# A change to a kernel

A Trainium2 kernel in raw Bass. Each change is traced through the code before it is run; then its result is given, and at the end why.

## The inputs

From the reference program:

~~~python
kernel_name = 'mk_gnn_resnorm_d4_gnn_r32_dc1c43'
~~~

The reference program's inputs, by name, type and shape:

~~~text
x: float32 [3125, 32]
src: int32 [53125]
dst: int32 [53125]
edge_attr_2: float32 [53125, 2]
L0_gnn_W_gat: float32 [32, 128]
L0_gnn_attn_l: float32 [4, 32]
L0_gnn_attn_r: float32 [4, 32]
L0_gnn_W_ih: float32 [96, 128]
L0_gnn_W_hh: float32 [96, 32]
L0_gnn_b_ih: float32 [96]
L0_gnn_b_hh: float32 [96]
L1_gnn_lambda_max: float32 [1]
L1_gnn_cheb_W: float32 [96, 32]
L1_gnn_cheb_b: float32 [32]
L1_gnn_src_W: float32 [32, 32]
L1_gnn_src_b: float32 [32]
L1_gnn_dst_W: float32 [32, 32]
L1_gnn_dst_b: float32 [32]
L1_gnn_attn: float32 [1, 32]
L2_gnn_weight: float32 [4, 4, 32, 32]
L3_gnn_beta: float32 [1]
~~~

## The kernel

This version passes the check below. Parts that the changes do not touch are left out, as marked.

~~~python
from contextlib import ExitStack
import concourse.bass as bass
from concourse import mybir
F32 = mybir.dt.float32
# ... lines 5 to 10 stand in the diff
BIG = 1.0e30
TINY = 1.0e-30
# ... lines 13 to 15 left out
class Count:
    def __init__(self, n=0):
        self.n = n
        self.reg = None
        self.per = 0
    def up(self, k=1):
        self.n += k
        return self.at()
    def at(self, ahead=0):
        if self.reg is None:
            return self.n + ahead
        return self.reg * self.per + (self.n + ahead)
    def enter(self, reg, per):
        self.reg, self.per, self.first = reg, per, self.n
    def leave(self, turns):
        assert self.n - self.first == self.per, (self.n - self.first, self.per)
        self.n = self.first + self.per * turns
        self.reg = None
def gnn_kernel(nc, x, src, dst, edge_attr, W_gat, attn_l, attn_r, W_ih, W_hh, b_ih, b_hh,
               lambda_max, cheb_W, cheb_b, src_W, src_b, dst_W, dst_b, attn, weight, beta, out):
    N, D = x.shape
    E = src.shape[0]
    H = attn_l.shape[0]
    P = 128
    NP = 125
    J = N // NP
    T = E // NP
    L = 25
    CH = T // L
    TURNS = (CH - 5) // 2
    HG = D + 1
    C0 = H * HG + H
    C1 = HG + 1
# ... lines 49 to 51 left out
    CELLS = KU - 1
# ... lines 53 to 59 left out
    GROUPS = [range(g, min(g + GT, J)) for g in range(0, J, GT)]
    last = len(GROUPS) - 1
    SPLINE_ORDER = [("transpose", 0), ("product", 0), ("transpose", 1)] + \
        [step for g in range(2, last + 1) for step in (("transpose", g), ("product", g - 1))] + [("product", last)]
    MID = N // 2
    assert MID <= 2048
    BANK = 512
    LS = 5
# ... lines 68 to 77 stand in the diff
            return ctx.enter_context(nc.sbuf_tensor(name, shape, dt))
        def sem(name):
            return ctx.enter_context(nc.semaphore(name))
# ... lines 81 to 96 left out
        dst_i = sb("dst_i", [NP, T], I32)
        fence = sb("fence", [P, 2])
# ... lines 99 to 106 stand in the diff
        no_carry_pq = sb("no_carry_pq", [NP, NP])
        ends = sb("ends", [NP, 4])
        node_i = sb("node_i", [P, J], I32)
        node_f = sb("node_f", [NP, J])
# ... lines 111 to 120 left out
        rows = sb("rows", [P, 2, L * W0])
        scan = sb("scan", [P, 2, L * C0])
        edges_d = sb("edges_d", [P, T * D])
# ... lines 124 to 128 left out
        prod = sb("prod", [NP, L, D])
        local = sb("local", [P, C0])
        mended = sb("mended", [P, C0])
# ... lines 132 to 148 stand in the diff
        src_f = sb("src_f", [NP, T])
# ... lines 150 to 159 stand in the diff
        w_lr = sb("w_lr", [D, 2 * H])
# ... lines 161 to 172 left out
        ps = ctx.enter_context(nc.psum_tensor("ps", [P, 8, 512], F32))
        consts_made = sem("consts_made")
        cleared = sem("cleared")
# ... lines 176 to 181 left out
        vec_done = sem("vec_done")
# ... lines 183 to 193 left out
        table_stored = sem("table_stored")
# ... lines 195 to 203 left out
        srcT_made = sem("srcT_made")
        srcT_turned = sem("srcT_turned")
        srcT_ready = sem("srcT_ready")
# ... lines 207 to 217 stand in the diff
        rows_used = sem("rows_used")
# ... lines 219 to 237 left out
        def chunks(eng, counts, step, between=None):
            before = [c.n for c, per in counts]
            step(0, 0, 0)
            step(1, 1, L)
            if between:
                between()
            counts = [(c, c.n - n if per is None else per) for (c, per), n in zip(counts, before)]
            with eng.Fori(0, TURNS) as turn:
                for c, per in counts:
                    c.enter(turn, per)
                step(2, 0, turn * (2 * L) + 2 * L)
                step(3, 1, turn * (2 * L) + 3 * L)
            for c, per in counts:
                c.leave(TURNS)
            for k in range(CH - 3, CH):
                step(k, k % 2, k * L)
        PASSES = {
# ... lines 255 to 257 left out
            "gatv2": (tab_fsrc_dram, D, scan1_dram, C1, 1),
            "agnn": (tab_x3_dram, HG, scan1_dram, C1, 1),
        }
# ... lines 261 to 288 stand in the diff
            z = [free[:, b * C * L:(b + 1) * C * L].rearrange("p (c t) -> p c t", t=L) for b in range(2)]
            return z, free[:, 2 * C * L:3 * C * L].rearrange("p (c t) -> p c t", t=L), C
        staged = edges_d[0:NP, 0:2 * LS * YROW].rearrange("p (b j c) -> p b j c", b=2, j=LS)
        slots = edges_d[:, 0:SLOTS * LS * CORNERS * D].rearrange("p (s c) -> p s c", s=SLOTS)
        at = 2 * LS * YROW
# ... lines 294 to 303 left out
        hots = [lay(scan[:, :, :].rearrange("p b c -> p (b c)"), 0, 4) + lay(bigT[:, :], 0, 1),
                lay(edges_d[:, :], 2 * SLOTS * LS * CORNERS * D, LS)]
# ... lines 306 to 309 left out
        with nc.Block() as block:
            @block.sync
            def _(sp):
# ... lines 313 to 352 left out
                def clear_starts():
# ... lines 354 to 356 left out
                    for a in range(0, T * D, 2 * L * C0):
                        sp.dma_start(flat[:, a:a + 2 * L * C0], whole).then_inc(starts32_cleared, SLOT)
                hots_n = Count()
                def run_pass(name, between=None):
                    table, width, scan_dram, C, heads = PASSES[name]
# ... lines 362 to 371 stand in the diff
                    def step(k, b, t0):
                        if gathered[b].n or k >= 2:
                            sp.wait_ge(rows_in[b], gathered[b].at())
                        sp.dma_start(idx[0:NP, b, :], src_grid[:, bass.ds(t0, L)]).then_inc(idx_in[b], SLOT)
# ... lines 376 to 380 left out
                        if k >= 2:
                            store(b, t0 - 2 * L)
                    def store(b, t0):
                        sp.wait_ge(rows_turned, scanned.up())
# ... lines 385 to 391 stand in the diff
                tabf = tab[:, :, :].rearrange("p j c -> p (j c)")
                scatf = scat[:, :, :].rearrange("p j c -> p (j c)")
                sp.wait_ge(srcT_ready, 1)
                TP = T // 5
                sp.dma_start(srcT_dram.rearrange("(i t) p -> t i p", t=TP),
                             src16[0:TP, 0, 0:5 * NP].rearrange("t (i p) -> t i p", i=5)).then_inc(srcT_stored, SLOT)
# ... lines 398 to 447 left out
            def _(pool):
# ... lines 449 to 453 left out
                tables = Count()
                pool.memset(ones[:, :], 1.0).then_inc(consts_made, 1)
                pool.memset(row_of[:, :], 0).then_inc(consts_made, 1)
                pool.memset(first_i[:, :], 0).then_inc(consts_made, 1)
                pool.memset(end_i[:, :], 0).then_inc(consts_made, 1)
                pool.memset(start_i[:, :], int(SKIP)).then_inc(consts_made, 1)
                pool.memset(mend_get_i[:, :], 0).then_inc(consts_made, 1)
                pool.memset(mend_put_i[:, :], int(SKIP)).then_inc(consts_made, 1)
# ... lines 462 to 468 stand in the diff
                    (before_pq, ALU.is_gt, 0, 1, -1),
                    (shift, ALU.is_equal, 1, 1, -1),
                ]:
                    pool.affine_select(t[:, :], ones[:, :], [[st, P]], op, 0.0, base=base,
# ... lines 473 to 479 stand in the diff
                def gather(o, table, index, s):
                    pool.indirect_dma_start(o, None, table, bass.IndirectOffsetOnAxis(index, 0)).then_inc(s, SLOT)
                def scatter(table, index, rows_, last):
                    pool.indirect_dma_start(table, bass.IndirectOffsetOnAxis(index, 0), rows_, None,
                                            bounds_check=last, oob_is_err=False).then_inc(scattered, SLOT)
# ... lines 485 to 566 left out
            def _(pe):
                operand, group, copied = Count(), Count(), Count()
                def in_groups(product, groups=GROUPS):
                    for tiles in groups:
# ... lines 571 to 573 left out
                        for a, j in enumerate(tiles):
                            ins = product(ps[:, n % 2, :], a, j)
                        ins.then_inc(group_in_psum, 1)
                        group.up()
                def all_copied():
# ... lines 579 to 615 stand in the diff
                    if heads == 0:
                        pe.wait_ge(rows_turned, (ORDER.index(name) + 1) * CH)
                        pe.matmul(ps[0:NP, 6, 0:C], carry_qp[:, :], scan[0:NP, 0, (L - 1) * C:L * C],
# ... lines 619 to 621 left out
                    for h in range(heads):
                        ins = pe.matmul(ps[0:NP, 6, h * NP:(h + 1) * NP], ones[0:NP, 0:NP], diag[:, h, :],
# ... lines 624 to 636 left out
                def sum_into_sources():
                    hot, act_hot, part = Count(), Count(), Count()
                    def turn_of(begin, end):
                        for c in range(SLOTS):
                            pe.wait_ge(parts_ready, part.up())
                            for t in range(LS):
# ... lines 643 to 651 left out
                                ins.then_inc(onehot_used, 1)
# ... lines 653 to 657 left out
                        turn_of(False, False)
# ... lines 659 to 665 stand in the diff
                    .then_inc(pe_for_vec, 1)
                pe.wait_ge(weights_loaded, SLOT * (18 + KU))
                pe.transpose(ps[:, 2, 0:3 * D], w_ih[:, :], ident[0:3 * D, 0:3 * D])
                pe.transpose(ps[:, 2, 3 * D:4 * D], w_gat[:, :], ident[0:D, 0:D])
                pe.transpose(ps[0:D, 3, 0:3 * D], w_hh[:, :], ident[0:3 * D, 0:3 * D]).then_inc(pe_for_vec, 1)
                pe.wait_ge(srcT_made, 1)
# ... lines 672 to 678 stand in the diff
                                                          ident[0:NP, 0:NP]))
# ... lines 680 to 684 left out
                for j in range(J):
                    ins = pe.matmul(ps[0:NP, 3, j * 2 * H:(j + 1) * 2 * H], tile_T(smallT, j)[0:D, :], w_lr[:, :],
# ... lines 687 to 738 left out
            def _(act):
                group, arg, value = Count(), Count(), Count()
                def copy_groups(place, source, func=ACT.Copy, groups=GROUPS):
                    for tiles in groups:
                        bank = ps[:, group.n % 2, :]
# ... lines 744 to 750 left out
                def columns(tiles):
# ... lines 752 to 808 stand in the diff
                        act.wait_ge(scan_stored[b], stored[b].at())
                    stored[b].up(SLOT)
# ... lines 811 to 817 stand in the diff
                        gathered[b].up(SLOT * (L - PE_COLS[name]))
                        apply(ACT.Exp, rw[:, b, :, 0:heads, :])
                        act.wait_ge(act_for_vec, value.at())
                        nc.scalar.activation(
# ... lines 822 to 844 stand in the diff
                        nc.scalar.activation(keep[:, :, 1:L],
# ... lines 846 to 866 stand in the diff
                    copy_groups(lambda tiles: aggn[:, tiles[0]:tiles[-1] + 1, :].rearrange("p j c -> p (j c)"),
                                lambda bank, n: bank[0:NP, 0:n * P], groups=[group_])
                act.wait_ge(group_copied, group.n)
                nc.scalar.activation(aggn[:, :, 0:2 * D], aggn[:, :, 0:2 * D], ACT.Sigmoid).then_inc(act_for_vec, 1)
                value.up()
# ... lines 872 to 879 stand in the diff
                    copy_groups(lambda tiles: smallT[0:D, columns(tiles)], lambda bank, n: bank[0:D, 0:n * NP],
                                ACT.Relu, [group_])
# ... lines 882 to 888 stand in the diff
                    if what == "transpose":
# ... lines 890 to 935 left out
                copy_groups(lambda tiles: work2[:, tiles[0]:tiles[-1] + 1, :],
# ... lines 937 to 943 stand in the diff
            @block.vector
            def _(vec):
                own = Count()
                pe_n, group_n, act_n = Count(), Count(), Count()
                gathered = [Count(), Count()]
                scanned = Count()
# ... lines 950 to 953 left out
                def per_node(slot, js=ALL):
# ... lines 955 to 985 stand in the diff
                vec.tensor_copy(base_f[:, :], base_i[0:NP, :])
                vec.tensor_copy(ends[:, 1:2], dst_i[:, T - 1:T]).then_inc(vec_done, 1)
                settle()
                for i in range(2):
                    ins = vec.tensor_scalar(diag[:, i, :], ident[0:NP, 0:NP], ends[:, i:i + 1], None, ALU.mult)
                ins.then_inc(vec_for_pe, 1)
# ... lines 992 to 1005 left out
                vec.tensor_scalar(per_node(ROW), per_node(CNT), -1.0, 0.0, ALU.add, ALU.max).then_inc(vec_done, 1)
# ... lines 1007 to 1022 stand in the diff
                vec.tensor_copy(w_ihT[:, :], ps[:, 2, 0:3 * D])
                for h in range(H):
                    ins = vec.tensor_copy(w_gatBD[h * D:(h + 1) * D, h * D:(h + 1) * D],
                                          ps[h * D:(h + 1) * D, 2, 3 * D:4 * D])
                ins.then_inc(vec_for_pe, 1)
# ... lines 1028 to 1096 left out
                def fill_edges(width, at):
# ... lines 1098 to 1100 left out
                    for i, (t0, t1) in enumerate(FILLS):
# ... lines 1102 to 1105 left out
                        for c in range(width):
                            ins = vec.tensor_tensor_scan(ed[:, t0:t1, c], same[:, t0:t1], ed[:, t0:t1, c],
                                                         ed[:, t0 - 1, c:c + 1] if i else 0.0, ALU.mult, ALU.add)
                        ins.then_inc(vec_done, 1)
                        settle()
                def begin_pass(name, table_, stores):
# ... lines 1112 to 1118 stand in the diff
                    vec.tensor_tensor(rest, table_, high, ALU.subtract).then_inc(vec_done, 1)
                    settle()
                    vec.tensor_copy(mid, rest).then_inc(vec_done, 1)
                    settle()
                    vec.tensor_tensor(rest, rest, mid, ALU.subtract).then_inc(vec_done, 1)
                    settle()
# ... lines 1125 to 1134 stand in the diff
                    vec.memset(keep[:, :, 0:1], 0.0)
                    vec.memset(mrun[:, 1, :, L:L + 1], -BIG).then_inc(vec_done, 1)
                    settle()
                def scan_chunk(z, keep, b):
# ... lines 1139 to 1141 left out
                    scanned.up()
                def softmax_pass(name, logits):
# ... lines 1144 to 1154 stand in the diff
                        for h in range(heads):
                            ins = vec.tensor_tensor_scan(mrun[:, b, h, 1:L + 1], brk[:, :], logit[:, h, :],
                                                         mrun[:, 1 - b, h, L:L + 1], ALU.add, ALU.max)
                        ins.then_inc(vec_done, 1)
# ... lines 1159 to 1163 left out
                        vec.tensor_tensor(rw[:, b, 0, 0:heads, :], rw[:, b, 0, 0:heads, :],
# ... lines 1165 to 1171 stand in the diff
                                          r[:, :, 0:D].rearrange("p t f -> p f t").unsqueeze(1)
                                          .broadcast_to([NP, heads, D, L]), ALU.mult).then_inc(rows_used, 1)
# ... lines 1174 to 1178 left out
                        for h in range(heads):
                            one_head = slice(h * HG, (h + 1) * HG)
                            ins = vec.scalar_tensor_tensor(z[b][:, one_head, 0], z[1 - b][:, one_head, L - 1],
                                                           rw[:, b, 0, h, 0:1], z[b][:, one_head, 0],
                                                           ALU.mult, ALU.add)
                        ins.then_inc(vec_done, 1)
# ... lines 1185 to 1191 stand in the diff
                        ins = vec.tensor_scalar(diag[:, h, :], ident[0:NP, 0:NP], mrun[:, 0, h, L:L + 1], None,
                                                ALU.mult)
                    ins.then_inc(vec_for_pe, 1)
# ... lines 1195 to 1234 left out
                    agg_n.up(LS * SLOT)
# ... lines 1236 to 1258 stand in the diff
                    rd = rden[:, js, 0:heads]
# ... lines 1260 to 1263 left out
                    vec.tensor_tensor(rd, rd, over(per_node(SOME, js), heads), ALU.mult).then_inc(vec_done, 1)
# ... lines 1265 to 1570 left out
~~~

## The check

Each version is built for the chip and then run in the instruction-level simulator with its race detector on. The run must end, and the outputs must be finite and agree with the reference within bounds. A version can fail by a data race, a semaphore race, a deadlock, NaN or inf, wrong values, a read of memory that it has not written, or a refusal by the build. The simulator fills memory that was never written with NaN and refuses most reads of bytes that still belong to an earlier tile. The race detector takes semaphore waits and drains, with what follows from them, as order. Queue order serves between TensorE's matmuls and transposes, except in the row-tile case below; on another engine it does not order a compute instruction's write after an earlier compute instruction's read, whatever the distance. It also counts as data races, when nothing orders them, two engines on one PSUM bank and 32-partition quadrant, reads included; two matmuls from different row tiles of one tiling mode into one bank and quadrant; and two Pool instructions in which different Q7 cores both read or both write the same 16 partitions, the cores being counted from each operand's start partition. A wait on an engine's compute instruction covers its earlier compute instructions. Most reads of SBUF or PSUM bytes last written under another tensor's name are refused, padding included.

## Change 1, to the kernel above

~~~diff
--- before.py
+++ after.py
@@ -5,6 +5,7 @@
 I32 = mybir.dt.int32
 BF16 = mybir.dt.bfloat16
 F16 = mybir.dt.float16
+U16 = mybir.dt.uint16
 ALU = mybir.AluOpType
 ACT = mybir.ActivationFunctionType
 X_AXIS = mybir.AxisListType.X
@@ -68,10 +69,13 @@
     SLOTS = L // LS
     BLOCKS = J // LS
     ACT_HOT = [(c, t) for c in range(SLOTS) for t in range(LS) if t == 4]
-    PE_COLS = {"gat": 8, "cheb0": 11, "cheb1": 11, "gatv2": 10, "agnn": 10}
+    PE_COLS = {"gat": 12, "cheb0": 14, "cheb1": 14, "gatv2": 14, "agnn": 14}
     PE_MOST = max(PE_COLS.values())
-    ACT_ROWS = {"gat": 2, "cheb0": 0, "cheb1": 0, "gatv2": 3, "agnn": 2}
-    PG = 4
+    LOTS = 5
+    PICKS = 5
+    assert J == LOTS * PICKS and all(n % 2 == 0 and n <= 16 for n in PE_COLS.values())
+    PAD = 4
+    ROUND = float(1 << 23)
     SLOT = 16
     with ExitStack() as ctx:
         def sb(name, shape, dt=F32):
@@ -99,8 +103,6 @@
         same = sb("same", [NP, T])
         ident = sb("ident", [P, P])
         ones = sb("ones", [P, P])
-        before_qp = sb("before_qp", [P, P])
-        before_pq = sb("before_pq", [P, P])
         shift = sb("shift", [P, P])
         carry_qp = sb("carry_qp", [NP, NP])
         carry_pq = sb("carry_pq", [NP, NP])
@@ -132,17 +134,18 @@
         diag = sb("diag", [NP, H, NP])
         cross = sb("cross", [NP, 2 * H * NP + H])
         crossT = cross[:, H * NP + H:].rearrange("p (h q) -> p h q", h=H)
-        three = cross[:, :].bitcast(BF16)
         small = sb("small", [NP, 4, H])
         X = sb("X", [NP, J, D])
         agg = sb("agg", [P, J, C0])
         aggn = sb("aggn", [NP, J, P])
         bigT = sb("bigT", [P, J * NP])
         smallT = sb("smallT", [P, J * NP])
+        before_qp, before_pq = bigT[:, 0:P], bigT[:, P:2 * P]
         tab = sb("tab", [P, J, W0])
         scat = sb("scat", [P, J, D])
         work = sb("work", [NP, J, D])
         work2 = sb("work2", [NP, J, D])
+        lots_f = work[:, :, :].rearrange("p j c -> p (j c)")[:, 0:T]
         rden = sb("rden", [NP, J, H])
         first_row = sb("first_row", [P, W0])
         attr = sb("attr", [NP, T, 2])
@@ -150,10 +153,12 @@
         srcc = sb("srcc", [NP, SLOTS, LS])
         srcc_neg = sb("srcc_neg", [NP, SLOTS, LS])
         nodes16 = sb("nodes16", [NP, N], F16)
-        node_c = sb("node_c", [NP, J])
-        node_c_neg = sb("node_c_neg", [NP, J])
-        src16 = sb("src16", [P, 2, PE_MOST * NP], F16)
-        stacks = sb("stacks", [P, D + HG + D + H], BF16)
+        lot_i = sb("lot_i", [P, LOTS], I32)
+        lot_f = sb("lot_f", [NP, LOTS])
+        pick_of = sb("pick_of", [NP, PICKS, T], U16)
+        picks = sb("picks", [NP, 2, PICKS, PE_MOST], U16)
+        idle = sb("idle", [NP, 16])
+        src16 = sb("src16", [P, 2, PE_MOST * NP + PAD], F16)
         stack3 = sb("stack3", [3 * D, D])
         w_gat = sb("w_gat", [D, P])
         att_lr = sb("att_lr", [D, 2, P])
@@ -207,11 +212,8 @@
         srcT_stored = sem("srcT_stored")
         src16_in = [sem("src16_in0"), sem("src16_in1")]
         source_hots_ready = sem("source_hots_ready")
-        source_half_ready = sem("source_half_ready")
-        source_act_ready = sem("source_act_ready")
-        source_hots_used = sem("source_hots_used")
-        parts_copied = sem("parts_copied")
         rows_gathered = sem("rows_gathered")
+        half_taken = sem("half_taken")
         rows_filled = sem("rows_filled")
         nodes16_made = sem("nodes16_made")
         fence_done = sem("fence_done")
@@ -261,28 +263,26 @@
         ORDER = list(PASSES)
         FILLS = [(0, T // 2), (T // 2, T)]
         GATHERED = {name: HG if name == "agnn" else D + H if name == "gat" else D for name in PASSES}
-        STACKS = {D: stacks[0:3 * D, 0:D], HG: stacks[0:3 * HG, D:D + HG],
-                  D + H: stacks[0:3 * (D + H), D + HG:2 * D + HG + H]}
         def table_parts(name):
             w = GATHERED[name]
-            return nodes16[:, :].bitcast(BF16)[:, 0:J * 3 * w].rearrange("p (j c) -> p j c", j=J)
+            return nodes16[:, :].bitcast(BF16)[:, 0:3 * J * w].rearrange("p (i c) -> p i c", i=3)
         def flat2(t):
             return t[0:NP, :, :].rearrange("p a b -> p (a b)")
         def source_hots(name):
             if name == "gat":
-                lots = [flat2(agg), flat2(aggn), bigT[0:NP, :], edges_d[0:NP, T * H + 3 * H * HG * L:],
-                        flat2(work), flat2(work2), flat2(prod)]
+                lots = [flat2(agg), flat2(aggn), flat2(work), flat2(work2)]
             elif name in ("cheb0", "cheb1"):
-                lots = [edges_d[0:NP, :], flat2(agg), flat2(work), flat2(work2)]
+                lots = [edges_d[0:NP, :]]
             else:
-                lots = [flat2(agg), flat2(aggn), smallT[0:NP, :], scan[0:NP, 0, L * C1:], scan[0:NP, 1, L * C1:],
-                        flat2(work), flat2(work2)]
-            n = PE_COLS[name] * NP
+                lots = [flat2(agg), flat2(aggn), smallT[0:NP, :], scan[0:NP, 0, L * C1:], scan[0:NP, 1, L * C1:]]
+            n = PE_COLS[name] * NP + PAD
             cut = [a.bitcast(BF16)[:, i * n:(i + 1) * n] for a in lots for i in range(2 * a.shape[1] // n)]
-            return cut[0:J]
-        def banks(name, b):
-            n = PE_COLS[name]
-            return [(3 * b + i, a, min(PG, n - a)) for i, a in enumerate(range(0, n, PG))]
+            assert len(cut) >= 2 * LOTS
+            return [cut[0:LOTS], cut[LOTS:2 * LOTS]]
+        columns_ps = ps[:, :, :].rearrange("p b c -> p (b c)").rearrange("p (i c) -> p i c", c=256)
+        def half_columns(name, half):
+            n = PE_COLS[name] // 2
+            return range(half * n, (half + 1) * n)
         def scan_views(name):
             C = max(PASSES[name][4], 0) * HG or D
             free = edges_d[0:NP, T * H:] if name == "gat" else bigT[0:NP, :]
@@ -362,10 +362,10 @@
                     grid = scan_dram.rearrange("(p t) c -> p (t c)", t=T)
                     def load_sources(k, b, t0):
                         if hots_n.n and k == 0:
-                            sp.wait_ge(source_hots_used, hots_n.at())
+                            sp.wait_ge(source_hots_ready, hots_n.at())
                         if k >= 2:
-                            sp.wait_ge(source_hots_used, hots_n.at(-BLOCKS))
-                        hots_n.up(BLOCKS)
+                            sp.wait_ge(source_hots_ready, hots_n.at(-1))
+                        hots_n.up()
                         n = PE_COLS[name]
                         sp.dma_start(src16[0:NP, b, 0:n * NP], srcT_dram[bass.ds(t0 + L - n, n), :]
                                      .rearrange("t p -> (t p)").partition_broadcast(NP)).then_inc(src16_in[b], SLOT)
@@ -385,7 +385,7 @@
                         sp.dma_start(grid[:, bass.ds(t0 * C, L * C)], scan[:, b, 0:L * C])\
                             .then_inc(scan_stored[b], SLOT)
                     load_sources(0, 0, 0)
-                    chunks(sp, [(gathered[0], None), (gathered[1], None), (scanned, 2), (hots_n, 2 * BLOCKS)], step,
+                    chunks(sp, [(gathered[0], None), (gathered[1], None), (scanned, 2), (hots_n, 2)], step,
                            between)
                     store(1, (CH - 2) * L)
                     store(0, (CH - 1) * L)
@@ -462,7 +462,8 @@
                 pool.memset(idx[:, :, :], 0).then_inc(consts_made, 1)
                 pool.iota(node_i[:, :], [[1, J]], base=0, channel_multiplier=J).then_inc(consts_made, 1)
                 pool.iota(base_i[:, :], [[1, 1]], base=0, channel_multiplier=T).then_inc(consts_made, 1)
-                pool.wait_ge(consts_made, 10)
+                pool.iota(lot_i[:, :], [[1, LOTS]], base=0, channel_multiplier=LOTS).then_inc(consts_made, 1)
+                pool.wait_ge(consts_made, 11)
                 for t, op, base, cm, st in [
                     (ident, ALU.is_equal, 0, 1, -1),
                     (before_qp, ALU.is_gt, 0, -1, 1),
@@ -473,7 +474,8 @@
                                        channel_multiplier=cm).then_inc(consts_made, 1)
                 for i, (t, value) in enumerate((
                                  (w_agg[:, :], 0.0), (w_gatBD[:, :], 0.0), (w_x[:, :], 0.0),
-                                 (smallT[D:D + 1, :], 1.0), (scat[:, :, :], 0.0), (mended[:, :], 0.0))):
+                                 (smallT[D:D + 1, :], 1.0), (scat[:, :, :], 0.0), (mended[:, :], 0.0),
+                                 (src16[:, :, :], 0.0))):
                     pool.memset(t, value).then_inc(cleared, 1)
                     pool.wait_ge(cleared, i + 1)
                 pool.memset(scan[:, :, :], 0.0).then_inc(scan_cleared, 1)
@@ -579,37 +581,27 @@
                     pe.wait_ge(group_copied, group.n)
                 def tile_T(t, j):
                     return t[:, j * NP:(j + 1) * NP]
-                hots_n, filled, act_n = Count(), Count(), Count()
+                hots_n, halves = Count(), Count()
                 def gather_rows(name):
                     w = GATHERED[name]
-                    hots_, table_ = source_hots(name), table_parts(name)
-                    def sum_parts(b, first):
-                        if not first:
-                            pe.wait_ge(rows_filled, filled.at())
-                        pe.wait_ge(parts_copied, filled.up())
-                        for i in range(PE_COLS[name]):
-                            ins = pe.matmul(ps[0:NP, 6 + b, i * w:(i + 1) * w], three[0:3 * w, i * NP:(i + 1) * NP],
-                                            STACKS[w], start=True, stop=True)
-                        ins.then_inc(rows_gathered, 1)
+                    hots_, parts_ = source_hots(name), table_parts(name)
                     def step(k, b, t0):
-                        if filled.n and k == 0:
-                            pe.wait_ge(rows_filled, filled.at())
-                        if k >= 2:
-                            pe.wait_ge(parts_copied, filled.at())
-                        for m in range(BLOCKS):
-                            pe.wait_ge(source_hots_ready, hots_n.up())
-                            if m == BLOCKS - 1 and ACT_ROWS[name]:
-                                pe.wait_ge(source_act_ready, act_n.up(ACT_ROWS[name]))
-                            for j in range(m * LS, (m + 1) * LS):
-                                for bank, a, n in banks(name, b):
-                                    ins = pe.matmul(ps[0:3 * w, bank, 0:n * NP], table_[:, j, :],
-                                                    hots_[j][:, a * NP:(a + n) * NP],
-                                                    start=(j == 0), stop=(j == J - 1))
-                            ins.then_inc(source_hots_used, 1)
-                            if m == 0 and k >= 1:
-                                sum_parts(1 - b, k == 1)
-                    chunks(pe, [(hots_n, 2 * BLOCKS), (filled, 2), (act_n, 2 * ACT_ROWS[name])], step)
-                    sum_parts(0, False)
+                        pe.wait_ge(source_hots_ready, hots_n.up())
+                        for half in range(2):
+                            halves.up()
+                            if halves.n > 2 or k >= 2:
+                                pe.wait_ge(half_taken, halves.at(-2))
+                            for i in half_columns(name, half):
+                                for lot in range(LOTS):
+                                    for part in range(3):
+                                        at = lot * PICKS * w
+                                        ins = pe.matmul(columns_ps[:, i, 0:PICKS * w],
+                                                        hots_[b][lot][:, i * NP:i * NP + P],
+                                                        parts_[:, part, at:at + PICKS * w],
+                                                        start=(lot == 0 and part == 0),
+                                                        stop=(lot == LOTS - 1 and part == 2))
+                            ins.then_inc(rows_gathered, 1)
+                    chunks(pe, [(hots_n, 2), (halves, 4)], step)
                 def mend(name):
                     table, width, scan_dram, C, heads = PASSES[name]
                     gather_rows(name)
@@ -659,7 +651,7 @@
                     for n in (part, act_hot, hot):
                         n.leave(CH - 2)
                     turn_of(False, True)
-                pe.wait_ge(consts_made, 14)
+                pe.wait_ge(consts_made, 15)
                 pe.wait_ge(vec_for_pe, operand.up())
                 pe.matmul(ps[0:NP, 4, 0:NP], ones[0:NP, 0:NP], diag[:, 0, :], start=True, stop=True)
                 pe.matmul(ps[0:NP, 4, NP:2 * NP], ones[0:NP, 0:NP], diag[:, 1, :], start=True, stop=True)\
@@ -672,7 +664,7 @@
                 TP = T // 5
                 for i in range(5):
                     ins = pe.transpose(ps[0:TP, 6 + i // 4, i % 4 * NP:(i % 4 + 1) * NP],
-                                       src_f[:, i * TP:(i + 1) * TP], ident[0:NP, 0:NP])
+                                       lots_f[:, i * TP:(i + 1) * TP], ident[0:NP, 0:NP])
                 ins.then_inc(srcT_turned, 1)
                 pe.wait_ge(x_loaded, SLOT)
                 in_groups(lambda bank, a, j: pe.transpose(bank[0:D, a * NP:(a + 1) * NP], X[:, j, :],
@@ -752,57 +744,7 @@
                     return slice(tiles[0] * NP, (tiles[-1] + 1) * NP)
                 scanned, stored = Count(), [Count(), Count()]
                 gathered = [Count(), Count()]
-                filled, used = Count(), Count()
-                def copy_gathered(k, b, name):
-                    width, w, n = PASSES[name][1], GATHERED[name], PE_COLS[name]
-                    if filled.n or k >= 1:
-                        act.wait_ge(rows_gathered, filled.at())
-                    act.wait_ge(source_hots_used, hots_n.up(BLOCKS))
-                    for bank, a, cols in banks(name, b):
-                        ins = nc.scalar.activation(three[0:3 * w, a * NP:(a + cols) * NP],
-                                                   ps[0:3 * w, bank, 0:cols * NP], ACT.Copy)
-                    ins.then_inc(parts_copied, 1)
-                    if filled.n and k == 0:
-                        act.wait_ge(rows_used, filled.at())
-                    if k >= 2:
-                        act.wait_ge(rows_used, filled.at(-1))
-                    act.wait_ge(rows_gathered, filled.up())
-                    nc.scalar.activation(
-                        rows[0:NP, b, (L - n) * width:L * width].rearrange("p (t c) -> p t c", c=width)[:, :, 0:w],
-                        ps[0:NP, 6 + b, 0:n * w].rearrange("p (t c) -> p t c", c=w), ACT.Copy)\
-                        .then_inc(rows_filled, 1)
-                hots_n = Count()
-                act_n, chunks_n, src16_n = Count(), Count(), [Count(), Count()]
-                def make_last_hots(k, b, name):
-                    if k >= CH:
-                        return
-                    src16_n[b].up(SLOT)
-                    n = PE_COLS[name] * NP
-                    if chunks_n.n:
-                        act.wait_ge(source_hots_used, chunks_n.at())
-                    chunks_n.up(BLOCKS)
-                    if not ACT_ROWS[name]:
-                        return
-                    half = tab[0:NP, :, :].rearrange("p j c -> p (j c)").bitcast(BF16)[:, 0:n]
-                    act.wait_ge(src16_in[b], src16_n[b].at())
-                    for j in range(J - ACT_ROWS[name], J):
-                        if act_n.n:
-                            act.wait_ge(source_act_ready, act_n.at())
-                        nc.scalar.activation(half, src16[0:NP, b, 0:n], ACT.Square, bias=node_c_neg[:, j:j + 1])\
-                            .then_inc(source_half_ready, 1)
-                        act.wait_ge(source_half_ready, act_n.up())
-                        nc.scalar.activation(source_hots(name)[j], half, ACT.Relu, bias=1.0, scale=-1.0)\
-                            .then_inc(source_act_ready, 1)
-                def begin_pass(name, tables):
-                    if ACT_ROWS[name]:
-                        act.wait_ge(table_stored, tables * SLOT)
-                        act.wait_ge(source_hots_ready, chunks_n.at(1))
-                    make_last_hots(0, 0, name)
-                    copy_gathered(0, 0, name)
-                    make_last_hots(1, 1, name)
-                def copy_next(k, b, name):
-                    if k < CH - 1:
-                        copy_gathered(k + 1, 1 - b, name)
+                filled = Count()
                 def turn_rows(k, b, C, z):
                     act.wait_ge(chunk_scanned, scanned.up())
                     if stored[b].n or k >= 2:
@@ -811,7 +753,7 @@
                     rows_ = scan[0:NP, b, 0:L * C].rearrange("p (t c) -> p t c", c=C)
                     n = z.shape[1]
                     return rows_[:, :, 0:n], z.rearrange("p c t -> p t c"), rows_[:, :, n:C]
-                def softmax_pass(name, tables):
+                def softmax_pass(name):
                     table, width, scan_dram, C, heads = PASSES[name]
                     z, keep, n = scan_views(name)
                     def step(k, b, t0):
@@ -822,23 +764,18 @@
                             keep.rearrange("p (h g) t -> p h g t", g=HG)[:, :, :, 1:L],
                             rw[:, b, 0, 0:heads, 1:L].unsqueeze(2).broadcast_to([NP, heads, HG, L - 1]),
                             ACT.Copy).then_inc(keep_ready, 1)
-                        copy_next(k, b, name)
                         to, of, maxima = turn_rows(k, b, C, z[b])
                         nc.scalar.activation(maxima, mrun[:, b, 0:heads, 1:L + 1].rearrange("p h t -> p t h"),
                                              ACT.Copy)
                         nc.scalar.activation(to, of, ACT.Copy).then_inc(rows_turned, 1)
-                        make_last_hots(k + 2, b, name)
-                    begin_pass(name, tables)
                     chunks(act, [(arg, 2), (value, 2), (scanned, 2), (stored[0], SLOT), (stored[1], SLOT),
-                                 (gathered[0], None), (gathered[1], None), (filled, 2),
-                                 (hots_n, 2 * BLOCKS), (act_n, 2 * ACT_ROWS[name]), (chunks_n, 2 * BLOCKS),
-                                 (src16_n[0], SLOT), (src16_n[1], SLOT)], step)
+                                 (gathered[0], None), (gathered[1], None)], step)
                     apply(ACT.Exp, cross[:, 0:heads * NP + heads])
-                def sum_pass(name, tables):
+                def sum_pass(name):
                     z, keep, n = scan_views(name)
                     def step(k, b, t0):
                         act.wait_ge(rows_in[b], gathered[b].up(SLOT * (L - PE_COLS[name])))
-                        act.wait_ge(rows_filled, filled.at())
+                        act.wait_ge(rows_filled, filled.up())
                         nc.scalar.activation(z[b], rows[0:NP, b, 0:L * D].rearrange("p (t c) -> p c t", c=D),
                                              ACT.Copy).then_inc(rows_used, 1)
                         act.wait_ge(vec_for_act, arg.up())
@@ -846,21 +783,16 @@
                                              samec[:, b, 1:L].unsqueeze(1).broadcast_to([NP, D, L - 1]),
                                              ACT.Copy).then_inc(act_for_vec, 1)
                         value.up()
-                        copy_next(k, b, name)
                         to, of, _ = turn_rows(k, b, D, z[b])
                         nc.scalar.activation(to, of, ACT.Copy).then_inc(rows_turned, 1)
-                        make_last_hots(k + 2, b, name)
-                    begin_pass(name, tables)
                     chunks(act, [(arg, 2), (value, 2), (scanned, 2), (stored[0], SLOT), (stored[1], SLOT),
-                                 (gathered[0], None), (gathered[1], None), (filled, 2),
-                                 (hots_n, 2 * BLOCKS), (act_n, 2 * ACT_ROWS[name]), (chunks_n, 2 * BLOCKS),
-                                 (src16_n[0], SLOT), (src16_n[1], SLOT)], step)
+                                 (gathered[0], None), (gathered[1], None), (filled, 2)], step)
                 def layer_norm():
                     apply(ACT.Sqrt, nodew[:, 7, :])
                 copy_groups(lambda tiles: smallT[0:D, columns(tiles)], lambda bank, n: bank[0:D, 0:n * NP])
                 apply(ACT.Sqrt, nodew[:, 4, :])
                 act.wait_ge(starts32_cleared, SLOT * (T * D // (2 * L * C0)))
-                softmax_pass("gat", 1)
+                softmax_pass("gat")
                 for group_ in GROUPS:
                     copy_groups(lambda tiles: bigT[:, columns(tiles)], lambda bank, n: bank[:, 0:n * NP],
                                 groups=[group_])
@@ -872,8 +804,8 @@
                 apply(ACT.Tanh, work[:, :, :])
                 apply(ACT.Exp, work2[:, :, :])
                 layer_norm()
-                sum_pass("cheb0", 2)
-                sum_pass("cheb1", 3)
+                sum_pass("cheb0")
+                sum_pass("cheb1")
                 for group_ in GROUPS:
                     copy_groups(lambda tiles: bigT[0:3 * D, columns(tiles)], lambda bank, n: bank[0:3 * D, 0:n * NP],
                                 groups=[group_])
@@ -882,7 +814,7 @@
                     copy_groups(lambda tiles: aggn[:, tiles[0]:tiles[-1] + 1, 0:2 * D],
                                 lambda bank, n: bank[0:NP, 0:n * 2 * D].rearrange("p (j c) -> p j c", j=n),
                                 groups=[group_])
-                softmax_pass("gatv2", 5)
+                softmax_pass("gatv2")
                 blocks_n = 0
                 for what, g in SPLINE_ORDER:
                     tiles = GROUPS[g]
@@ -937,7 +869,7 @@
                             lambda bank, n: bank[0:NP, 0:n * D].rearrange("p (j c) -> p j c", j=n))
                 layer_norm()
                 apply(ACT.Sqrt, nodew[:, 7, :])
-                softmax_pass("agnn", 7)
+                softmax_pass("agnn")
                 for j in range(0, J, LS):
                     apply(ACT.Exp, nodew[:, 0:2, j:j + LS])
                     apply(ACT.Sqrt, nodew[:, 7, j:j + LS])
@@ -955,31 +887,52 @@
                     return nodew[:, slot, js]
                 def over(a, n):
                     return a.unsqueeze(len(a.shape)).broadcast_to(list(a.shape) + [n])
-                hots_n, filled = Count(), Count()
+                halves = Count()
                 src16_n = [Count(), Count()]
-                making = {"row": J, "last": J}
+                making = {"lot": LOTS}
                 def start_hots(k, b, name):
-                    making.update(row=0 if k < CH else J, b=b, hots=source_hots(name), n=PE_COLS[name] * NP,
-                                  last=J - ACT_ROWS[name])
+                    making.update(lot=0 if k < CH else LOTS, b=b, hots=source_hots(name)[b],
+                                  n=PE_COLS[name] * NP + PAD)
                     if k < CH:
                         vec.wait_ge(src16_in[b], src16_n[b].up(SLOT))
                 def more_hots(count=1):
-                    for j in range(making["row"], min(making["row"] + count, making["last"])):
-                        if j % LS == 0 and not making.get("first"):
-                            vec.wait_ge(source_hots_used, hots_n.at(1 - BLOCKS))
-                        ins = vec.tensor_scalar(making["hots"][j], src16[0:NP, making["b"], 0:making["n"]],
-                                                node_c[:, j:j + 1], None, ALU.is_equal)
-                        if j % LS == LS - 1 or j == making["last"] - 1:
+                    for lot in range(making["lot"], min(making["lot"] + count, LOTS)):
+                        ins = vec.tensor_scalar(making["hots"][lot], src16[0:NP, making["b"], 0:making["n"]],
+                                                lot_f[:, lot:lot + 1], None, ALU.is_equal)
+                        if lot == LOTS - 1:
                             ins.then_inc(source_hots_ready, 1)
-                            hots_n.up()
-                        making["row"] = j + 1
+                        making["lot"] = lot + 1
+                def make_picks(k, b, t0, name):
+                    n = PE_COLS[name]
+                    if k < CH:
+                        vec.tensor_scalar(picks[:, b, :, 0:n], pick_of[:, :, bass.ds(t0 + L - n, n)], 1.0, None,
+                                          ALU.mult).then_inc(vec_done, 1)
+                        settle()
+                def take_half(k, b, half, name):
+                    if k >= CH:
+                        return
+                    width, w, n = PASSES[name][1], GATHERED[name], PE_COLS[name]
+                    cols = half_columns(name, half)
+                    to = rows[0:NP, b, (L - n) * width:L * width].rearrange("p (t c) -> p t c", c=width)
+                    vec.wait_ge(rows_gathered, halves.up())
+                    for pick in range(PICKS):
+                        if pick:
+                            settle()
+                        vec.memset(idle[:, half * 8 + pick:half * 8 + pick + 1], 0.0)
+                        ins = vec.copy_predicated(to[:, cols[0]:cols[-1] + 1, 0:w],
+                                                  over(picks[:, b, pick, cols[0]:cols[-1] + 1], w),
+                                                  columns_ps[0:NP, cols[0]:cols[-1] + 1, pick * w:(pick + 1) * w])
+                        if pick < PICKS - 1:
+                            ins.then_inc(vec_done, 1)
+                    ins.then_inc(half_taken, 1)
                 def settle():
                     more_hots()
                     vec.wait_ge(vec_done, own.up())
+                vec.memset(rows[0:NP, :, :], 0.0)
                 vec.memset(same[:, 0:1], 0.0).then_inc(vec_done, 1)
                 settle()
                 vec.wait_ge(graph_loaded, SLOT)
-                vec.wait_ge(consts_made, 14)
+                vec.wait_ge(consts_made, 15)
                 vec.tensor_copy(ends[:, 0:1], dst_i[:, 0:1])
                 vec.tensor_copy(first_i[0:NP, :], dst_i[:, 0:1])
                 vec.tensor_copy(node_f[:, :], node_i[0:NP, :])
@@ -1007,16 +960,25 @@
                 settle()
                 vec.tensor_copy(row_of[0:NP, :], per_node(ROW)).then_inc(vec_for_pool, 1)
                 vec.wait_ge(weights_loaded, SLOT * (18 + KU))
-                vec.wait_ge(cleared, 6)
+                vec.wait_ge(cleared, 7)
+                vec.tensor_copy(lot_f[:, :], lot_i[0:NP, :])
                 vec.tensor_scalar(src_f[:, :], src_f[:, :].bitcast(I32), -float(MID), None, ALU.add)\
-                    .then_inc(srcT_made, 1)
-                vec.tensor_scalar(node_c[:, :], node_f[:, :], -float(MID), None, ALU.add)
-                vec.tensor_scalar(node_c_neg[:, :], node_f[:, :], -1.0, float(MID), ALU.mult, ALU.add)
-                for w in STACKS:
-                    vec.tensor_tensor(STACKS[w], ident[0:3 * w, 0:w], ident[0:3 * w, w:2 * w], ALU.add)\
-                        .then_inc(vec_done, 1)
-                    settle()
-                    vec.tensor_tensor(STACKS[w], STACKS[w], ident[0:3 * w, 2 * w:3 * w], ALU.add)
+                    .then_inc(vec_done, 1)
+                settle()
+                vec.tensor_scalar(lots_f[:, :], src_f[:, :], 1.0 / PICKS, (MID - 2.0) / PICKS, ALU.mult, ALU.add)\
+                    .then_inc(vec_done, 1)
+                settle()
+                vec.tensor_scalar(lots_f[:, :], lots_f[:, :], ROUND, None, ALU.add).then_inc(vec_done, 1)
+                settle()
+                vec.tensor_scalar(lots_f[:, :], lots_f[:, :], -ROUND, None, ALU.add).then_inc(srcT_made, 1)
+                vec.wait_ge(srcT_made, 1)
+                pick = work2[:, :, :].rearrange("p j c -> p (j c)")[:, 0:T]
+                vec.tensor_scalar(pick, lots_f[:, :], -float(PICKS), None, ALU.mult).then_inc(vec_done, 1)
+                settle()
+                vec.tensor_tensor(pick, pick, src_f[:, :], ALU.add).then_inc(vec_done, 1)
+                settle()
+                for i in range(PICKS):
+                    vec.tensor_scalar(pick_of[:, i, :], pick, float(i - MID), None, ALU.is_equal)
                 for i in range(3):
                     vec.tensor_copy(stack3[i * D:(i + 1) * D, :], ident[i * D:(i + 1) * D, i * D:(i + 1) * D])
                 vec.wait_ge(pe_for_vec, pe_n.up())
@@ -1112,7 +1074,8 @@
                     w = GATHERED[name]
                     rest = bigT[0:NP, 0:J * w] if name == "gat" else scan[0:NP, 1, 0:J * w]
                     rest = rest.rearrange("p (j c) -> p j c", j=J)
-                    high, mid, low = (table_parts(name)[:, :, i * w:(i + 1) * w] for i in range(3))
+                    high, mid, low = (table_parts(name)[:, i, :].rearrange("p (j c) -> p j c", j=J)
+                                      for i in range(3))
                     vec.wait_ge(vec_for_sync, stores)
                     vec.tensor_copy(high, table_).then_inc(vec_done, 1)
                     settle()
@@ -1125,10 +1088,10 @@
                     vec.tensor_copy(low, rest).then_inc(vec_done, 1)
                     settle()
                     for k in range(2):
-                        making["first"] = name == "gat" and k == 0
                         start_hots(k, k, name)
-                        more_hots(J)
-                HOT_COUNTS = [(hots_n, 2 * BLOCKS), (filled, 2), (src16_n[0], SLOT), (src16_n[1], SLOT)]
+                        more_hots(LOTS)
+                    make_picks(0, 0, 0, name)
+                HOT_COUNTS = [(halves, 4), (src16_n[0], SLOT), (src16_n[1], SLOT)]
                 def start_scans(name):
                     z, keep, n = scan_views(name)
                     vec.memset(z[1][:, :, L - 1:L], 0.0)
@@ -1144,11 +1107,15 @@
                     table, width, scan_dram, C, heads = PASSES[name]
                     z, keep, n = scan_views(name)
                     start_scans(name)
+                    take_half(0, 0, 0, name)
                     def step(k, b, t0):
                         r = rows[0:NP, b, 0:L * width].rearrange("p (t w) -> p t w", w=width)
                         vec.wait_ge(rows_in[b], gathered[b].up(SLOT * (L - PE_COLS[name])))
-                        vec.wait_ge(rows_filled, filled.up())
+                        vec.wait_ge(rows_gathered, halves.at(1))
                         start_hots(k + 2, b, name)
+                        take_half(k, b, 1, name)
+                        make_picks(k + 1, 1 - b, t0 + L, name)
+                        vec.wait_ge(half_taken, halves.at())
                         vec.tensor_scalar(brk[:, :], same[:, bass.ds(t0, L)], -1.0, BIG, ALU.add, ALU.mult)
                         logits(r, t0)
                         vec.tensor_copy(mrun[:, b, 0:heads, 0:1], mrun[:, 1 - b, 0:heads, L:L + 1])
@@ -1165,7 +1132,7 @@
                                           brk[:, :].unsqueeze(1).broadcast_to([NP, heads, L]), ALU.add)\
                             .then_inc(vec_for_act, 1)
                         zh = z[b].rearrange("p (h g) t -> p h g t", g=HG)
-                        more_hots(LS)
+                        more_hots(LOTS)
                         vec.wait_ge(act_for_vec, act_n.up())
                         w = rw[:, b, 1, 0:heads, :]
                         vec.tensor_tensor(zh[:, :, 0:D, :], w.unsqueeze(2).broadcast_to([NP, heads, D, L]),
@@ -1185,7 +1152,7 @@
                         settle()
                         vec.wait_ge(keep_ready, kept.up())
                         scan_chunk(z, keep, b)
-                        more_hots(J)
+                        take_half(k + 1, 1 - b, 0, name)
                     chunks(vec, [(gathered[0], None), (gathered[1], None), (own, None), (act_n, 2),
                                  (kept, 2), (used, 2), (scanned, 2)] + HOT_COUNTS, step)
                     for h in range(heads):
@@ -1236,23 +1203,30 @@
                 def sum_pass(name):
                     z, keep, n = scan_views(name)
                     start_scans(name)
+                    vec.wait_ge(rows_used, used.at())
+                    take_half(0, 0, 0, name)
                     def step(k, b, t0):
                         vec.tensor_scalar(samec[:, b, :], same[:, bass.ds(t0, L)], 1.0, None, ALU.mult)\
                             .then_inc(vec_for_act, 1)
                         gathered[b].up(SLOT * (L - PE_COLS[name]))
-                        filled.up()
+                        vec.wait_ge(rows_gathered, halves.at(1))
                         start_hots(k + 2, b, name)
-                        more_hots(2 * LS)
+                        take_half(k, b, 1, name)
+                        vec.wait_ge(half_taken, halves.at())
+                        vec.memset(idle[:, 15:16], 0.0).then_inc(rows_filled, 1)
+                        used.up()
+                        make_picks(k + 1, 1 - b, t0 + L, name)
+                        more_hots(LOTS)
                         vec.wait_ge(act_for_vec, act_n.up())
                         vec.wait_ge(chunk_scanned, scanned.at())
                         vec.scalar_tensor_tensor(z[b][:, :, 0], z[1 - b][:, :, L - 1], samec[:, b, 0:1],
                                                  z[b][:, :, 0], ALU.mult, ALU.add).then_inc(vec_done, 1)
                         settle()
                         scan_chunk(z, keep, b)
-                        more_hots(J)
+                        vec.wait_ge(rows_used, used.at(-1))
+                        take_half(k + 1, 1 - b, 0, name)
                     chunks(vec, [(gathered[0], None), (gathered[1], None), (own, None), (act_n, 2),
-                                 (scanned, 2)] + HOT_COUNTS, step)
-                    used.up(CH)
+                                 (used, 2), (scanned, 2)] + HOT_COUNTS, step)
                     finish_sums()
                 def divide(heads, js):
                     a = agg[0:NP, js, 0:heads * HG].rearrange("p j (h g) -> p j h g", g=HG)
~~~

### Trace

**Step 1. The hunks in order.**
- dtypes: U16 added.
- Constants: `PE_COLS` becomes 12 for gat and 14 for the other four passes. `LOTS` and `PICKS` are 5, with `PAD` 4 and `ROUND` 2^23. `ACT_ROWS` and `PG` go.
- Buffers: `before_qp/pq` become views of `bigT`, `lots_f` a view of `work`. `three`, `stacks` and `node_c*` go. `lot_i`, `lot_f`, `pick_of`, `picks` and `idle` are new, and `src16` widens.
- Semaphores: four go, and `half_taken` comes.
- Helpers: `table_parts` becomes part-major, `source_hots` returns two sets of five, and `columns_ps` and `half_columns` replace `banks`.
- sync: the src16 refill waits on `source_hots_ready`.
- Pool: one iota and one memset more; the waits become 11, 15 and 7.
- PE: `gather_rows` fills PSUM by halves; the transposes read `lots_f`.
- ACT: the hot-making and copy code is removed.
- Vector: `make_picks` and `take_half` are added, lot/pick arithmetic is added, and both passes are rewired.

**Step 2. Constants and counts.** `J == LOTS * PICKS` gives J = 25, N = 3125, MID = 1562. The `consts_made` waits rise by the one iota: 10 to 11, and 14 to 15. `cleared` has seven entries and vec waits for 7. Counts agree.

**Step 3. Hot operands and padding.** PE reads `hots_[b][lot][:, i * NP:i * NP + P]`. For n = 14 the last i is 13, so the read ends at 1625+128 = 1753, and a hot has 14*125+4 = 1754 columns. The hot is computed from `src16[0:NP, b, 0:n]`, whose last four columns no DMA fills. Pool's `(src16[:, :, :], 0.0)` fills them before `cleared` reaches 7, which vec awaits. gat reads up to column 1503, and 1500..1503 are still zero because its DMA writes only 0:1500. Padding is written.

**Step 4. PE operand shapes.** Stationary is 125 partitions by 128 columns, bf16. Moving is `PICKS * w` columns; every column block of `columns_ps` has 256 fp32. With w = D+H for gat, `3 * (D + H)` was a partition count of the old code, so w ≤ 42 and 5w ≤ 210, which fits in 256. `columns_ps` has 16 blocks, and n ≤ 14. A block lies inside one bank.

**Step 5. Hot buffers reused: can vec overwrite a hot that PE still reads?** `start_hots(k + 2, b, name)` follows `vec.wait_ge(rows_gathered, halves.at(1))`. At k = 0 halves.n is 1 after `take_half(0, 0, 0)`, so the wait is for 2, both halves of chunk 0. In a middle step k the wait is 2k+2. The PE increment sits on the last matmul of the half, and matmuls complete in order. That wait closes it. The src16 refill for chunk k waits for `hots_n.at(-1)` = k-1 ready sets, that is, the set of chunk k-2, the last user of that buffer. Also closed.

**Step 6. Liveness.** PE chunk k half 0 (number 2k+1) waits for half_taken ≥ 2k-1, which is half 0 of chunk k-1. Half 1 (2k+2) waits for 2k. Vec takes 2k in step k-1 and 2k+1 at its end, after PE has gathered them. Per turn of two chunks PE raises halves 4 times and vec 4 times, matching `(halves, 4)`. At k = CH-1 `take_half` returns early, so the total is 2·CH on both sides. No cycle appears.

**Step 7. Which banks do the two halves use?** A bank holds 512 fp32, so block i lies in bank i // 2. gat: n/2 = 6, half 0 is blocks 0..5 in banks 0..2, half 1 is blocks 6..11 in banks 3..5. These are disjoint. For cheb0, n = 14 and n/2 = 7: half 0 is blocks 0..6, banks 0..3, and half 1 is blocks 7..13, banks 3..6. Block 6 is bank 3 columns 0..255, block 7 is bank 3 columns 256..511. The halves share bank 3.

**Step 8. Is anything ordering vec's read of half 0 against PE's write of half 1?** PE, cheb0, a middle chunk k: half 0 ends with `ins.then_inc(rows_gathered, 1)`. Then `halves.up()` and `pe.wait_ge(half_taken, halves.at(-2))`, which demands the half 1 of chunk k-1, not the half 0 just finished. PE goes straight to i = 7 and writes bank 3, partitions 0..127. Vec meanwhile passes `vec.wait_ge(rows_gathered, halves.up())` for half 0 and issues five `copy_predicated` reading `columns_ps[0:NP, 0:7, ...]`, block 6 in bank 3 included, with a settle between each. The `half_taken` increment for that half comes after all five, and PE waits for it only at the next chunk's half 0. The other direction also lacks order: PE's next half 0 writes block 6 after waiting only for the previous half 0, while vec may be reading block 7. The Trainium skill's PSUM page says that different columns of the same bank and quadrant still collide and that nothing arbitrates. Accumulation bits are harmless here, since block 6 is complete when block 7's start flag clears the bank's bits; the collision itself is the fault. It recurs in cheb0, cheb1, gatv2 and agnn.

**Step 9. Lot arithmetic.** For source s, lots_f = (s-1562)/5 + 312 = (s-2)/5, then + 2^23, then − 2^23. s = 7 gives 1.0, s = 4 gives 0.4, which goes to 0. s = 0 gives -0.4: the sum 8388607.6 lies below 2^23, where fp32 spacing is 0.5, so it becomes 8388607.5 and the result is -0.5. s = 1 gives 8388607.8, nearest 8388608, result 0. So source 0 matches no lot. Its pick is 2.5-1562 = -1559.5, which equals no i-1562, so no predicate is set and the row keeps stale contents. Edges from node 0 in PE columns get wrong rows: a second, value-level fault.

**Step 10. Remaining places.** `copy_predicated` has a U16 mask and a fp32 PSUM source, one tensor from PSUM only, all starting at partition 0. Consecutive picks have settles between them. The initial `vec.memset(rows[0:NP, :, :], 0.0)` supplies bytes for unpredicated elements. The order of Pool's gathers after it, and the readers of `before_qp/pq` in `bigT`, stand in lines left out. The SBUF total cannot be formed; growth is a few KiB of `pick_of` and `src16` against the removed tiles.

**Step 11. Weighing.** No refusal or deadlock is visible. gat's banks are disjoint, so the first fault is expected in cheb0: PE writing block 7 of bank 3 while vec reads block 6, with no wait between them on any schedule. The source-0 rounding would give wrong values afterwards, but the race detector is met first. The forecast is a data race by PSUM bank conflict.

Verdict before the run: it fails with a data race (chance of passing: 3 in 100).

### Result

The version failed with a data race.

~~~text
PsumBankConflict: PSUM bank conflict (core 0): DVE READ(ps) and the earlier PE WRITE(ps) both use PSUM bank 3, partitions 0-31, and nothing orders them: the earlier instruction is PE instruction #3329 and engine DVE is only synchronized with PE instructions through #3314.
Prior Instruction I-4687 :  PE Matmult out=[dt.float32@ps_set+1792:[[4096, 128], [1, 160]]] in=[dt.bfloat16@nodes16_set+2240:[[3125, 125], [1, 160]], dt.bfloat16@edges_d_set+7891:[[27200, 125], [1, 128]]] start_tensor_calc=False stop_tensor_calc=True tile_size=(128, 128) tile_position=(0, 0) 
Current Instruction I-13262 : DVE CopyPredicated out=[dt.float32@rows_set+352:[[2000, 125], [1, 224]]] in=[dt.uint16@picks_set:[[140, 125], [1, 7], [0, 32]], dt.float32@ps_set:[[4096, 125], [256, 7], [1, 32]]]  update:S[vec_done]++1
~~~

## Trying a fix

Steps 7 and 8 found this fault: block 6 of half 0, which DVE CopyPredicated I-13262 reads over seven blocks, shares bank 3 with block 7, written by PE instruction #3329 at offset 1792. The cut must fall on a bank boundary. Step 9's source-0 rounding is mended too.

~~~diff
--- before.py
+++ after.py
@@ -76,5 +76,5 @@
     assert J == LOTS * PICKS and all(n % 2 == 0 and n <= 16 for n in PE_COLS.values())
     PAD = 4
-    ROUND = float(1 << 23)
+    ROUND = float(3 << 22)
     SLOT = 16
     with ExitStack() as ctx:
@@ -282,6 +282,7 @@
         columns_ps = ps[:, :, :].rearrange("p b c -> p (b c)").rearrange("p (i c) -> p i c", c=256)
         def half_columns(name, half):
-            n = PE_COLS[name] // 2
-            return range(half * n, (half + 1) * n)
+            n = PE_COLS[name]
+            cut = n // 2 + n // 2 % 2
+            return range(cut, n) if half else range(0, cut)
         def scan_views(name):
             C = max(PASSES[name][4], 0) * HG or D
~~~

Columns split 8 and 6, so the halves use banks 0..3 and 4..6; gat keeps 6 and 6. PE and vec share `half_columns`, no count changes, and no new bank is touched. With `ROUND` at 3 * 2^22 the spacing stays 1 on both sides, so source 0 gets lot 0. The remaining risk is a fault in cheb0 or later that the race hid, such as buffer reuse resting on left-out lines. Chance of passing: 80 in 100.

The patched version passed the check.

The pass confirms that the 8 and 6 split leaves nothing unordered that the check reports, though the patched version was not run on a chip. It cures the race without an added wait and keeps all 14 columns; the halves of those passes are now unequal. The `ROUND` edit was not tested alone, and no run showed wrong values from the old constant, so the pass does not prove that edit.

## Why change 1 failed

The deciding rule, in the message and on the Trainium skill's PSUM page, is that two engines on one bank and quadrant need an order even at different columns. Before the change, `banks` gave each buffer its own banks from `3 * b`, two in gat and three in the other passes, and the sums went to bank `6 + b`, so a handoff per buffer kept the engines apart. On a chip the page reports `PSUM_COLLISION` and mostly wrong read data, so it harms there too.

The trace in hindsight. The verdict before the run was right, by the right cause. Steps 7 and 8 decided it, and the run confirms them.

Step 9 recomputes: source 0 gives -0.4, then 8388607.5, then -0.5, so no lot and no pick match. With `ROUND` at 12582912 the sum stays where the spacing is 1 and the result is 0. The failed version, run with the old constant, stopped at the race. So step 11's remark that the rounding would give wrong values afterwards was not shown by that run.

Step 10 left the order of Pool's gathers and the readers of `before_qp/pq` to lines left out, and formed no space total. The patched version's pass settles these for the checker.

To carry over. When a PSUM buffer is split into halves handed between PE and another engine by separate counts, compute the bank of the last block of one half and of the first block of the next, for each size. With equal adjoining halves that start at a bank boundary, an odd number of half-bank blocks in each makes them share a bank. A shared bank is safe only where waits order the two engines' accesses or where they use different quadrants.
